# A change to a kernel

A Trainium2 kernel in raw Bass. Each change is traced through the code before it is run; then its result is given, and at the end why.

## The inputs

From the reference program:

~~~python
kernel_name = 'mk_flamingo_gated_d1_seqx_r8_ae8b08'
~~~

The reference program's inputs, by name, type and shape:

~~~text
x: float32 [128, 64, 128]
ctx_1024: float32 [128, 64, 128]
mask_BxS2_ik0: int32 [128, 64]
g_xattn: float32 [1]
g_ffn: float32 [1]
L0_xattn_WQ: float32 [128, 128]
L0_xattn_WK: float32 [128, 128]
L0_xattn_WV: float32 [128, 128]
L0_xattn_WO: float32 [128, 128]
L0_ffn_gate_w: float32 [8, 128]
L0_ffn_gate_b: float32 [8]
L0_ffn_w1: float32 [8, 128, 128]
L0_ffn_b1: float32 [8, 128]
L0_ffn_w3: float32 [8, 128, 128]
L0_ffn_b3: float32 [8, 128]
L0_ffn_w2: float32 [8, 128, 128]
L0_ffn_b2: float32 [8, 128]
L0_ffn_ws1: float32 [256, 128]
L0_ffn_bs1: float32 [256]
L0_ffn_ws3: float32 [256, 128]
L0_ffn_bs3: float32 [256]
L0_ffn_ws2: float32 [128, 256]
L0_ffn_bs2: float32 [128]
~~~

## The kernel

This version passes the check below. Parts that the changes do not touch are left out, as marked.

~~~python
import concourse.bass as bass
from concourse import mybir
from contextlib import ExitStack
BATCH, SEQ, DIM, HEADS = 128, 64, 128, 16
DK = DIM // HEADS
EXPERTS, INTER, TOPK, SHARED = 8, 128, 2, 256
TOKENS = BATCH * SEQ
TILE = 128
TILES = TOKENS // TILE
UT = 2
UNITS = TILES // UT
UTOK = UT * TILE
UB = UTOK // SEQ
HALF = SEQ // 2
NEG = -1.0e30
EPS = 1e-5
SCORE_SCALE = float(DK) ** -0.5
HG = 4
VW = 2 * DK + 2
VBUFS = 4
SETUP = 4 + 3 * 4 + 7
GROUP_UNITS = (4,) * 4 + (2,) * 3 + (1,) * 10
PER_STEP = 5
GT = UT * max(GROUP_UNITS)
RING = 12
ROW = DIM + 2
ETILE = 256
REGION = TOKENS + ETILE
SPARE = EXPERTS * REGION
ETILES = (TOPK * TOKENS // ETILE + EXPERTS - 1 + 1) // 2 * 2
SPARES = ETILES - TOPK * TOKENS // ETILE
PADS = EXPERTS + SPARES
WROW = 3 * INTER + 2 + DIM
EARLY = 5
UNSHARED = (0, 1, 5, 9, 13, 17, 21, 25, 29)
AHEAD = 3
SLOTS = 8
CG = 4
class Group:
    def __init__(self, k, first, units):
        self.k, self.first, self.units = k, first, units
        self.last = first + units - 1
        self.tiles = UT * units
        self.place = first % RING
        self.slots = slice(self.place * UT, (self.place + units) * UT)
        assert self.place + units <= RING
def all_groups():
    first, found = 0, []
    for k, units in enumerate(GROUP_UNITS):
        found.append(Group(k, first, units))
        first += units
    assert first == UNITS
    return found
GROUPS = all_groups()
GROUP_OF = [g for g in GROUPS for _ in range(g.units)]
ENDING = {g.last: g for g in GROUPS}
def rows_sent(u):
    return 16 * TOPK * UT * (u // RING + 1)
def copies_landed(g):
    return 16 * sum(1 for o in GROUPS if o.place == g.place and o.k <= g.k)
def is_unit(n):
    return 0 <= n < UNITS
class Links:
    def __init__(self, engine, sem):
        self.engine, self.sem, self.count = engine, sem, 0
    def done(self, ins):
        ins.then_inc(self.sem, 1)
        self.count += 1
    def wait(self, apart=False):
        if apart:
            wait_apart(self.engine, (self.sem, self.count))
        else:
            self.engine.wait_ge(self.sem, self.count)
def wait_apart(engine, *waits):
    for s, v in waits:
        engine.wait_ge(s, v)
    engine.nop(nofuse=True)
def spread(ap, axis, n):
    wide = ap.unsqueeze(axis)
    shape = list(wide.shape)
    shape[axis] = n
    return wide.broadcast_to(shape)
def build_program(nc, x, inputs_t, mask, attention_w, shared_w, experts, consts, dest_rows, pad_rows, out):
    f32, bf16, i32, u32 = mybir.dt.float32, mybir.dt.bfloat16, mybir.dt.int32, mybir.dt.uint32
    ALU, ACT, AX = mybir.AluOpType, mybir.ActivationFunctionType, mybir.AxisListType
    routed = nc.dram_tensor("routed_rows", [SPARE + SPARES * ETILE, ROW], f32, kind="Internal").ap()
    results = nc.dram_tensor("expert_results", [TOPK * TOKENS + PADS * ETILE, DIM], f32, kind="Internal").ap()
    ctx = ExitStack()
    with ctx:
        def sb(name, shape, dt=f32):
            return ctx.enter_context(nc.sbuf_tensor(name, shape, dt))
        def sem(name):
            return ctx.enter_context(nc.semaphore(name))
        X = sb("X", [128, TILES, DIM])
        X2T = sb("X2T", [128, TOKENS])
        CST = sb("CST", [128, consts.shape[1]])
        DEST = sb("DEST", [128, TOPK, TILES], i32)
        at = {}
        pos = 0
        for name, width in CONST_WIDTHS:
            at[name] = CST[:, pos:pos + width]
            pos += width
        ident, iota8, tri8, iota_pairs, CENTRE = (at[n] for n in ("ident", "iota8", "tri8", "iota_pairs", "centre"))
        IB = sb("IB", [128, 128], bf16)
        TRI = sb("TRI", [128, HALF], bf16)
        RANK = sb("RANK", [128, 128], bf16)
        ONES = sb("ONES", [128, 128], bf16)
        BASE = sb("BASE", [128, EXPERTS], bf16)
        TG = sb("TG", [128, 2])
        NM, MASKED = sb("NM", [128, TILES]), sb("MASKED", [128, TILES])
        CARRY = sb("CARRY", [128, EXPERTS], bf16)
        AW = sb("AW", [128, attention_w.shape[1]])
        WQ_IN, WK, WV, WO = (AW[:, i * DIM:(i + 1) * DIM] for i in range(4))
        GW, GB = AW[:, 4 * DIM:4 * DIM + EXPERTS], AW[:, 4 * DIM + EXPERTS:4 * DIM + 2 * EXPERTS]
        GATES = AW[:, 4 * DIM + 2 * EXPERTS:4 * DIM + 2 * EXPERTS + 2]
        WQ = sb("WQ", [128, DIM])
        SW = sb("SW", [128, shared_w.shape[1]])
        WS1, WS3 = SW[:, 0:SHARED], SW[:, SHARED:2 * SHARED]
        WS2 = SW[:, 2 * SHARED:2 * SHARED + SHARED // 128 * DIM].rearrange("p (c d) -> p c d", d=DIM)
        BS = SW[:, 2 * SHARED + SHARED // 128 * DIM:2 * SHARED + SHARED // 128 * DIM + 4].rearrange("p (w c) -> p w c", w=2)
        BS2 = SW[:, 2 * SHARED + SHARED // 128 * DIM + 4:]
        MI = sb("MI", [128, TILES], i32)
        (consts_in, weights_in, mask_in, dest_in, shared_in, gates_done, setup, wq_raw, wq_done) = (sem(n) for n in (
            "consts_in", "weights_in", "mask_in", "dest_in", "shared_in", "gates_done", "setup", "wq_raw", "wq_done"))
        BANKS = ctx.enter_context(nc.psum_tensor("BANKS", [128, 8, 512], f32))
        PS = [BANKS[:, i, :] for i in range(8)]
        with ExitStack() as own:
            def sa(name, shape, dt=f32):
                return own.enter_context(nc.sbuf_tensor(name, shape, dt))
            LATE = sa("LATE", [128, SLOTS * 2 * WROW])
            WB = LATE[:, :].rearrange("p (s t c) -> p s t c", s=SLOTS, t=2)
            wide = 2 * HEADS * SEQ
            PH = LATE[:, 0:wide].rearrange("p (a g c) -> p a g c", a=2, g=4)
            PL = LATE[:, wide:2 * wide].rearrange("p (a g h k) -> p a g h k", a=2, g=4, h=HG)
            KB = LATE[:, 2 * wide:3 * wide].rearrange("p (a h c) -> p a h c", a=2, h=HG)
            ST1, ST2 = sa("ST1", [128, UT, 6]), sa("ST2", [128, UT, 6])
            MV, RS, VE = sa("MV", [128, 2 * UT, 2]), sa("RS", [128, 2 * UT]), sa("VE", [128, 2 * UT])
            NB, NG = sa("NB", [128, UT]), sa("NG", [128, UT])
            RQ = sa("RQ", [128, 2, UT])
            HALFNEG, EPSV = (sa(n, [128, 2 * UT]) for n in ("HALFNEG", "EPSV"))
            XCT = sa("XCT", [128, 2, 2, UTOK])
            QK = sa("QK", [128, 3, UTOK])
            MX = sa("MX", [128, 2, 4, HG])
            PT = sa("PT", [128, 4, 512])
            VX = sa("VX", [128, VBUFS, 2, 2, HEADS // 2, VW])
            R = sa("R", [128, UT * 8, 2])
            A = sa("A", [128, UT, DIM])
            AT = sa("AT", [128, UTOK])
            LM = sa("LM", [128, GT, 2 * EXPERTS])
            I8 = sa("I8", [128, GT, 8], u32)
            OH = sa("OH", [128, GT, TOPK, EXPERTS], bf16)
            OHS = sa("OHS", [128, GT, EXPERTS], bf16)
            CNT = sa("CNT", [128, EXPERTS])
            NL = sa("NL", [128, GT, EXPERTS + TOPK])
            EX = sa("EX", [128, GT, EXPERTS + TOPK])
            Z, RZ = sa("Z", [128, GT]), sa("RZ", [128, GT])
            OP = sa("OP", [128, GT, TOPK, EXPERTS])
            PF = sa("PF", [128, GT, TOPK])
            IDX = sa("IDX", [128, TOPK, RING * UT], i32)
            STAGE = sa("STAGE", [128, TOPK, RING * UT, ROW])
            S, T, M0, M1 = PS[0:4], PS[4:6], PS[6], PS[7]
            SCORES = BANKS[:, 0:4, :].rearrange("p g (t h k) -> p g t h k", t=UT, h=HG)
            LOGITS, RANKS = T[1][:, UTOK:UTOK + UT * EXPERTS], T[1][:, UTOK + UT * EXPERTS:UTOK + UT * EXPERTS + GT * EXPERTS]
            LAST_WO, LAST_LOGITS, LAST_RANKS = (M1, T[1]), T[0][:, 0:UT * EXPERTS], M1[:, UTOK:UTOK + GT * EXPERTS]
            LAST_COUNT, LAST_XT = T[1][:, 0:EXPERTS], S[3][:, 0:UTOK]
# ... lines 166 to 179 left out
            CI, NTI, NTF = sa("CI", [128, EXPERTS], i32), sa("NTI", [128, EXPERTS], i32), sa("NTF", [128, EXPERTS])
            UPTO, INC, SKIP = sa("UPTO", [128, EXPERTS, EXPERTS]), sa("INC", [128, EXPERTS]), sa("SKIP", [128, EXPERTS])
            PAST, PSKIP = sa("PAST", [128, 2, EXPERTS]), sa("PSKIP", [128, 2, EXPERTS])
            EOF, ROF, RO2 = sa("EOF", [128, 2]), sa("ROF", [128, 2]), sa("RO2", [128, 2])
            META = sa("META", [128, 2, 2], i32)
            XB = sa("XB", [128, SLOTS, 2, 2, ROW])
            XTB = XCT[:, :, :, :].rearrange("p a b c -> p a (b c)")
            SG = sa("SG", [128, 2, ETILE])
            HT = sa("HT", [128, 2, 2, ETILE])
            YB = sa("YB", [128, 2, 2, DIM])
            YW = sa("YW", [128, 2, 2, 2, DIM])
            SGS = sa("SGS", [128, 2, UTOK])
            HS = sa("HS", [128, 2, 2, UTOK])
            ZB = sa("ZB", [128, UT, DIM])
            TX, H, SH, ZP, YP = PS[0], PS[1:3], PS[3:5], PS[5], PS[6:8]
            SH_EARLY = (PS[0:2], PS[2:4])
# ... lines 196 to 202 left out
            def run(step):
                for n in range(-2, UNITS):
                    step(n)
            END = UNITS - 1
            LAST = [GROUP_OF[END - 3 + k] for k in range(4)]
            assert all(g.units == 1 for g in LAST)
            def count(n, first, last):
                return min(max(n - first + 1, 0), last - first + 1)
            def turns(n):
                return count(n, 2, UNITS - 1)
            def t1_uses(n):
                return count(n, 2, UNITS - 1)
            def stats_taken(n):
                return count(n, -1, UNITS + 1)
            def tiles_of(u):
                return slice(u * UT, (u + 1) * UT)
            def slots_of(u):
                g = GROUP_OF[u]
                return range((u - g.first) * UT, (u - g.first + 1) * UT)
            def ring_of(u):
                return range(u % RING * UT, u % RING * UT + UT)
            def placing(n):
                return ENDING.get(n - 4)
            SP_PADS, ACT_PADS = (0, 2, 4, 6, 7), (1, 3, 5)
            def run_early(step):
                for m in range(EARLY + 1):
                    step(m)
            STEPS = ETILES // 2
            SHARED_STEPS = [n for n in range(STEPS) if n not in UNSHARED]
            assert len(SHARED_STEPS) == UNITS - EARLY
            WITHIN = "the expert's number is capped, and the lists and spare tiles hold every row that follows from the counts"
            def run_b(engine, step):
                for n in range(-1, STEPS + 1):
                    step(*(divmod(n, SLOTS) if n >= 0 else (0, -1)))
            def is_step(it, j):
                return 0 <= SLOTS * it + j < STEPS
            def has_shared(it, j):
                return SLOTS * it + j in SHARED_STEPS
            def shared_unit(it, j):
                return EARLY + SHARED_STEPS.index(SLOTS * it + j)
            def own_par(it, j):
                return shared_unit(it, j) % 2
            def later(it, j, m):
                return SLOTS * it + j >= m
            def slot(j):
                return j % SLOTS, j // SLOTS
            @block.sync
            def _(sp):
                def load_x(u):
                    sp.dma_start(X[:, tiles_of(u), :], x[:, tiles_of(u), :]).then_inc(x_in[u % 2], 16)
                def load_t(u):
                    sp.dma_start(XCT[:, u % 2, :, :], inputs_t[:, u * 2 * UTOK:(u + 1) * 2 * UTOK]).then_inc(t_in[u % 2], 16)
# ... lines 255 to 259 left out
                sp.dma_start(DEST[:, :, :], dest_rows).then_inc(dest_in, 16)
                sp.wait_ge(setup, SETUP)
                def step(n):
                    e, f, i, u, w, v = n + 2, n + 1, n, n - 1, n - 2, n - 3
# ... lines 264 to 277 left out
                def copy_rows(g):
                    sp.wait_ge(xn2_done, g.last + 1)
                    sp.dma_start(STAGE[:, 1, g.slots, 0:DIM], STAGE[:, 0, g.slots, 0:DIM]).then_inc(stage_in[g.place], 16)
# ... lines 281 to 290 left out
                def places_of(n):
                    return nc.values_load_multi_w_load_instructions(
                        META[n:n + 1, :, :], engines=[mybir.EngineType.SP], min_val=0,
                        max_val=SPARE + (SPARES - 1) * ETILE, skip_runtime_bounds_check_because=WITHIN)[1]
                def load_weights(b, places):
                    for p in range(2):
                        expert = nc.s_assert_within(places[2 * p + 1], 0, EXPERTS - 1, skip_runtime_bounds_check_because=WITHIN)
                        sp.dma_start(WB[:, b, p, :], experts[bass.ds(expert * 128, 128), :]).then_inc(tiles_in[b], 16)
                def load_rows(b, places):
                    for p in range(2):
                        sp.dma_start(XB[:, b, p, :, :], routed[bass.ds(places[2 * p], ETILE), :].rearrange("(p a) c -> p a c", a=2)).then_inc(tiles_in[b], 16)
# ... lines 302 to 309 left out
                def expert_step(it, j):
                    n = SLOTS * it + j
                    if not AHEAD <= n < STEPS:
                        return
                    b, turn = slot(j)
                    if n >= SLOTS:
                        sp.wait_ge(sent[b], 64 * (it + turn))
                    places = places_of(n)
                    load_weights(b, places)
                    load_rows(b, places)
                run_b(sp, expert_step)
            @block.tensor
            def _(pe):
                pe.wait_ge(consts_in, 16)
                pe.wait_ge(weights_in, 16)
                nc.tensor.matmul(M1[:, 0:DIM], CENTRE, WQ_IN, start=True, stop=True).then_inc(wq_raw, 1)
                pe.wait_ge(wq_done, 1)
                pe.wait_ge(setup, SETUP)
                def scores(i):
                    for g in range(4):
                        rows = slice(32 * g, 32 * g + 32)
                        nc.tensor.matmul(S[g].rearrange("p (c k) -> p c k", k=SEQ)[:, :, HALF:], IB[rows, :], spread(TRI[rows, :], 1, UT * HG),
                                         start=True, stop=False, tile_position=(32 * g, 0), skip_group_check=True)
                    for t in reversed(range(UT)):
                        for b in range(UB):
                            for g in range(4):
                                rows, cols = slice(32 * g, 32 * g + 32), slice(32 * b, 32 * b + 32)
                                k0 = 0 if t else HALF
                                last = nc.tensor.matmul(
                                    SCORES[cols, g, t, :, k0:], QK[rows, i % 2, t * TILE + 32 * b:t * TILE + 32 * b + 32],
                                    KB[rows, i % 2, :, SEQ * b:SEQ * b + SEQ - k0], start=False, stop=True, tile_position=(32 * g, 32 * b),
                                    skip_group_check=True)
                    last.then_inc(s_ready, 1)
                def turn(u, p, half):
                    for g in (2 * half, 2 * half + 1):
                        for c in range(2):
                            o = 256 * (g % 2) + 128 * c
                            if p is PH:
                                cols = PH[:, u % 2, g, 128 * c:128 * c + 128]
                            else:
                                cols = PL[:, u % 2, g, 2 * c:2 * c + 2, :]
                            last = nc.tensor.transpose(T[half][:, o:o + 128], cols, ident)
                    last.then_inc(t_ready, 1)
                def p_v(u, t):
                    for hp in range(HEADS // 2):
                        for b in range(UB):
                            q = slice(32 * b, 32 * b + 32)
                            o = 128 * (hp % 4) + 32 * b
                            c = (t * (HEADS // 2) + hp) * VW
                            last = nc.tensor.matmul(M0[q, c:c + VW], PT[:, 2 * (1 - t) + hp // 4, o:o + 32],
                                                    VX[:, u % VBUFS, b // 2, b % 2, hp, :], start=True, stop=True,
                                                    tile_position=(0, 32 * b), skip_group_check=True)
                    return last
                def ranks(g, RANKS=RANKS):
                    c = g.tiles * EXPERTS
                    nc.tensor.matmul(RANKS[:, 0:c], RANK[:, :], OHS[:, 0:g.tiles, :], start=True, stop=False)
                    nc.tensor.matmul(RANKS[:, 0:c], ONES[:, :], spread(BASE[:, :], 1, g.tiles), start=False, stop=False)
                    for t in range(g.tiles - 1):
                        nc.tensor.matmul(RANKS[:, (t + 1) * EXPERTS:c], ONES[:, :], spread(OHS[:, t, :], 1, g.tiles - 1 - t),
                                         start=False, stop=False)
                    return nc.tensor.matmul(RANKS[:, 0:c], ONES[:, :], spread(CARRY[:, :], 1, g.tiles), start=False, stop=True)
                def inner(banks, unit):
                    cols = X2T[:, bass.ds(unit * UTOK, UTOK)]
                    for c in range(2):
                        nc.tensor.matmul(banks[0][:, c * UTOK:(c + 1) * UTOK], WS1[:, c * 128:c * 128 + 128], cols, start=True, stop=True)
                    for c in range(2):
                        last = nc.tensor.matmul(banks[1][:, c * UTOK:(c + 1) * UTOK], WS3[:, c * 128:c * 128 + 128], cols,
                                                start=True, stop=True)
                    last.then_inc(sh_ready, 1)
                def inner_ahead(unit):
                    pe.wait_ge(sub_done, 2 * UNITS)
                    pe.wait_ge(x2t_out, unit + 1)
                    pe.wait_ge(shared_in, 16)
                    inner(SH_EARLY[unit], unit)
                def step(n):
# ... lines 385 to 401 left out
                    if is_unit(w):
                        pe.wait_ge(norm_done, w + 1)
                        for t in range(UT):
                            last = nc.tensor.transpose(M0[:, t * TILE:(t + 1) * TILE], A[:, t, :], ident)
                    if is_unit(v):
                        pe.wait_ge(xn2_done, v + 1)
                        for t, s in enumerate(ring_of(v)):
                            last = nc.tensor.transpose(M0[:, UTOK + t * TILE:UTOK + (t + 1) * TILE], STAGE[:, 0, s, 0:DIM], ident)
                    if is_unit(w) or is_unit(v):
                        last.then_inc(turned, 1)
                    if is_unit(e):
                        pe.wait_ge(t_in[e % 2], 16 * (e // 2 + 1))
                        if e >= 1:
                            pe.wait_ge(v_out, 4 * e)
                        nc.tensor.matmul(M1[:, 0:UTOK], WQ[:, :], XCT[:, e % 2, 0, :], start=True, stop=True)
                        nc.tensor.matmul(M1[:, UTOK:2 * UTOK], WK, XCT[:, e % 2, 1, :], start=True, stop=True).then_inc(qk_ready, 1)
                    if is_unit(u):
                        pe.wait_ge(exp_done, 2 * u + 2)
                        pe.wait_ge(filled, u + 1)
                        for half in range(2):
                            pe.wait_ge(pt_out, 4 * u + 1 + half)
                            turn(u, PL, half)
                    if is_unit(u):
                        if is_unit(w):
                            pe.wait_ge(at_out, w + 1)
                        if is_unit(v):
                            pe.wait_ge(x2t_out, v + 1)
                        pe.wait_ge(pt_out, 4 * u + 2)
                        pe.wait_ge(v_out, 4 * (u + 1))
# ... lines 431 to 437 left out
                    if is_unit(w):
                        pe.wait_ge(at_out, w + 1)
                        for t in range(UT):
                            last = nc.tensor.matmul(T[1][:, t * DIM:(t + 1) * DIM], AT[:, t * TILE:(t + 1) * TILE], WO, start=True,
                                                    stop=True)
                    if is_unit(v):
                        pe.wait_ge(x2t_out, v + 1)
                        for t in range(UT):
                            last = nc.tensor.matmul(LOGITS[:, t * EXPERTS:(t + 1) * EXPERTS],
                                                    X2T[:, v * UTOK + t * TILE:v * UTOK + (t + 1) * TILE], GW, start=True, stop=True)
                    if g or is_unit(w) or is_unit(v):
                        last.then_inc(t1_ready, 1)
                    if is_unit(u):
                        p_v(u, 0).then_inc(pv_ready, 1)
                    if is_unit(e):
                        pe.wait_ge(qk_out, e + 1)
                        for t in range(UT):
                            last = nc.tensor.matmul(M1[:, t * DIM:(t + 1) * DIM], XCT[:, e % 2, 1, t * TILE:(t + 1) * TILE], WV,
                                                    start=True, stop=True)
                        last.then_inc(v_ready, 1)
                run(step)
                def last_ranks(k):
                    g = LAST[k]
                    pe.wait_ge(oh_done, g.k + 1)
                    pe.wait_ge(carry_done, g.k)
                    ranks(g, LAST_RANKS).then_inc(ranks_ready, 1)
                def last_turn_a(u):
                    pe.wait_ge(norm_done, u + 1)
                    for t in range(UT):
                        last = nc.tensor.transpose(M0[:, t * TILE:(t + 1) * TILE], A[:, t, :], ident)
                    last.then_inc(a_turned, 1)
                def last_turn_x(u):
                    pe.wait_ge(xn2_done, u + 1)
                    for t, s in enumerate(ring_of(u)):
                        last = nc.tensor.transpose(LAST_XT[:, t * TILE:(t + 1) * TILE], STAGE[:, 0, s, 0:DIM], ident)
                    last.then_inc(x_turned, 1)
                def last_wo(u):
                    pe.wait_ge(at_out, u + 1)
                    for t in range(UT):
                        last = nc.tensor.matmul(LAST_WO[u - END + 1][:, t * DIM:(t + 1) * DIM], AT[:, t * TILE:(t + 1) * TILE], WO,
                                                start=True, stop=True)
                    last.then_inc(wo_ready, 1)
                def last_logits(u):
                    pe.wait_ge(x2t_out, u + 1)
                    for t in range(UT):
                        last = nc.tensor.matmul(LAST_LOGITS[:, t * EXPERTS:(t + 1) * EXPERTS],
                                                X2T[:, u * UTOK + t * TILE:u * UTOK + (t + 1) * TILE], GW, start=True, stop=True)
                    last.then_inc(logits_ready, 1)
                pe.wait_ge(exp_done, 2 * END + 1)
# ... lines 487 to 499 left out
                    turn(END, PL, half)
                pe.wait_ge(op_done, LAST[0].k + 1)
                last_wo(END - 1)
                pe.wait_ge(x2t_out, END - 1)
                pe.wait_ge(pt_out, 4 * END + 2)
                p_v(END, 1)
                pe.wait_ge(pt_out, 4 * END + 3)
                last_logits(END - 2)
                pe.wait_ge(pt_out, 4 * END + 4)
                p_v(END, 0).then_inc(pv_ready, 1)
                pe.wait_ge(resid, END)
                last_ranks(1)
                last_turn_a(END)
                last_wo(END)
                last_turn_x(END - 1)
                pe.wait_ge(lg_done, END - 1)
                last_logits(END - 1)
                inner_ahead(0)
                pe.wait_ge(op_done, LAST[1].k + 1)
                last_ranks(2)
                pe.wait_ge(x2t_out, END)
                last_turn_x(END)
                pe.wait_ge(lg_done, END)
                last_logits(END)
                inner_ahead(1)
                pe.wait_ge(op_done, LAST[2].k + 1)
                last_ranks(3)
                pe.wait_ge(resid, UNITS)
                for t in range(UT):
                    nc.tensor.matmul(LAST_COUNT, ONES[:, :], OHS[:, t, :], start=(t == 0), stop=False)
                nc.tensor.matmul(LAST_COUNT, ONES[:, :], CARRY[:, :], start=False, stop=True).then_inc(count_ready, 1)
                def outer(par):
                    for t in range(UT):
                        for c in range(2):
                            last = nc.tensor.matmul(ZP[:, t * DIM:(t + 1) * DIM], HS[:, par, c, t * TILE:(t + 1) * TILE],
                                                    WS2[:, c, :], start=(c == 0), stop=(c == 1))
                    last.then_inc(z_ready, 1)
                def early_step(m):
                    if 2 <= m < EARLY:
                        pe.wait_ge(hs_done, 2 * m - 2)
                        inner(SH_EARLY[m % 2], m)
                    if m >= 1:
                        pe.wait_ge(hs_done, 2 * m)
                        if m >= 2:
                            pe.wait_ge(zb_done, m - 1)
                        outer((m - 1) % 2)
                run_early(early_step)
                def expert_step(it, j):
                    n = SLOTS * it + j
                    if is_step(it, j):
# ... lines 550 to 552 left out
                        for p in range(2):
                            cols = XTB[:, j % 2, p * ETILE:(p + 1) * ETILE]
                            nc.tensor.matmul(H[p][:, 0:ETILE], WB[:, j % SLOTS, p, 0:128], cols, start=True, stop=True)
                            nc.tensor.matmul(H[p][:, ETILE:2 * ETILE], WB[:, j % SLOTS, p, 128:256], cols, start=True,
                                             stop=True).then_inc(h_ready, 1)
                    if has_shared(it, j):
                        m = shared_unit(it, j)
                        pe.wait_ge(hs_done, 2 * m)
                        inner(SH, m)
                    if is_step(it, j + 1):
# ... lines 563 to 566 left out
                        for p in range(2):
                            for a in range(2):
                                last = nc.tensor.transpose(TX[:, p * ETILE + a * 128:p * ETILE + a * 128 + 128],
                                                           XB[:, b, p, a, 0:DIM], ident)
                        last.then_inc(tx_ready, 1)
# ... lines 572 to 587 left out
            def _(act):
# ... lines 589 to 592 left out
                nc.scalar.activation(TG[:, :], GATES, ACT.Tanh).then_inc(gates_done, 1)
                act.wait_ge(setup, SETUP)
                def copy(dst, src):
                    return nc.scalar.activation(dst, src, ACT.Copy)
                def p_out(u, c):
                    act.wait_ge(t_ready, 4 * u + c + 1)
                    if c == 0 and u >= 1:
                        act.wait_ge(pv_ready, u)
                    copy(PT[:, c, :], T[c % 2][:, :]).then_inc(pt_out, 1)
                def soften(i):
                    act.wait_ge(rs_done, stats_taken(i - 1))
                    for t, p in ((1, PH[:, i % 2]), (0, PL[:, i % 2, :, :, 0:HALF])):
                        act.wait_ge(sub_done, 2 * i + 2 - t)
                        nc.scalar.activation(p, p, ACT.Exp, scale=RQ[:, i % 2, t:t + 1]).then_inc(exp_done, 1)
                def step(n):
# ... lines 608 to 615 left out
                    if is_unit(w):
                        act.wait_ge(turned, turns(n))
                        copy(AT[:, :], M0[:, 0:UTOK]).then_inc(at_out, 1)
                    if is_unit(v):
                        act.wait_ge(turned, turns(n))
                        copy(X2T[:, v * UTOK:(v + 1) * UTOK], M0[:, UTOK:2 * UTOK]).then_inc(x2t_out, 1)
                    if is_unit(e):
                        act.wait_ge(qk_ready, e + 1)
# ... lines 624 to 640 left out
                def normalise(w):
                    act.wait_ge(rs_done, stats_taken(w + 2))
                    act.wait_ge(resid, w + 1)
                    if w >= RING:
                        act.wait_ge(scattered[w % RING], rows_sent(w - RING))
                    for t, s in enumerate(ring_of(w)):
                        ins = nc.scalar.activation(STAGE[:, 0, s, 0:DIM], X[:, w * UT + t, :], ACT.Identity,
                                                   bias=NB[:, t:t + 1], scale=RS[:, UT + t:UT + t + 1])
                    ins.then_inc(xn2_done, 1)
                def exponents(g):
                    act.wait_ge(nl_done, g.k + 1)
                    nc.scalar.activation(EX[:, 0:g.tiles, :], NL[:, 0:g.tiles, :], ACT.Exp).then_inc(e_done, 1)
                def last_a_out(k):
                    act.wait_ge(a_turned, k + 1)
                    copy(AT[:, :], M0[:, 0:UTOK]).then_inc(at_out, 1)
                def last_x_out(v):
                    act.wait_ge(x_turned, v - END + 3)
                    copy(X2T[:, v * UTOK:(v + 1) * UTOK], LAST_XT).then_inc(x2t_out, 1)
# ... lines 659 to 674 left out
                def pad():
                    act.wait_ge(counts_known, 1)
                    for e in ACT_PADS:
                        rows = act.value_load(CI[0:1, e:e + 1], min_val=0, max_val=TOKENS)
                        act.dma_start(routed[bass.ds(rows + e * REGION, ETILE), :], pad_rows[e * ETILE:(e + 1) * ETILE, :]).then_inc(padded, 16)
                def gate(banks, m):
                    act.wait_ge(sh_ready, m + 1)
                    for c in range(2):
                        nc.scalar.activation(SGS[:, c, :], banks[0][:, c * UTOK:(c + 1) * UTOK], ACT.Silu,
                                             bias=BS[:, 0, c:c + 1]).then_inc(sgs_done, 1)
                def early_step(m):
                    if m < EARLY:
                        if m >= 1:
                            act.wait_ge(hs_done, 2 * m)
                        gate(SH_EARLY[m % 2], m)
                    if m == 1:
                        pad()
# ... lines 692 to 701 left out
                        if later(it, j, 3):
                            b, turn = slot(j - 3)
                            act.wait_ge(sent[b], 64 * (it + turn + 1))
                        for p in range(2):
                            act.wait_ge(yb_done, 2 * n - 1 + p)
                            for a in range(2):
                                nc.scalar.activation(YW[:, (j - 1) % 2, p, a, :], YB[:, p, a, :], ACT.Copy,
                                                     scale=XB[:, (j - 1) % SLOTS, p, a, DIM:DIM + 1]).then_inc(yw_done, 1)
                run_b(act, expert_step)
            @block.vector
            def _(dve):
                own_v = Links(dve, dve_own)
                nc.vector.memset(EPSV[:, :], EPS).then_inc(setup, 1)
                nc.vector.memset(HALFNEG[:, :], -0.5).then_inc(setup, 1)
                nc.vector.memset(CARRY[:, :], 0.0).then_inc(setup, 1)
                nc.vector.memset(KB[:, :, :, :], 0.0).then_inc(setup, 1)
                for p in range(VBUFS):
                    nc.vector.memset(VX[:, p].rearrange("p b t h c -> p (b t h c)"), 0.0).then_inc(setup, 1)
                wait_apart(dve, (setup, 4 + VBUFS))
                for p in range(VBUFS):
                    for j in range(2):
                        nc.vector.memset(VX[SEQ * j:SEQ * j + SEQ, p, :, :, :, 2 * DK + j:2 * DK + j + 1].rearrange("p b t h c -> p (b t h) c"),
                                         1.0).then_inc(setup, 1)
                dve.wait_ge(consts_in, 16)
                for dst, name in ((IB, "same_place"), (TRI, "tri"), (RANK, "rank"), (ONES, "ones"), (BASE, "base")):
                    nc.vector.tensor_copy(dst[:, :], at[name]).then_inc(setup, 1)
                dve.wait_ge(mask_in, 16)
                nc.vector.tensor_scalar(NM[:, :], MI[:, :], 0.0, SCORE_SCALE, ALU.is_equal, ALU.mult).then_inc(setup, 1)
                nc.vector.tensor_scalar(MASKED[:, :], MI[:, :], 0.0, None, ALU.not_equal).then_inc(setup, 1)
                dve.wait_ge(wq_raw, 1)
                nc.vector.tensor_copy(WQ[:, :], M1[:, 0:DIM]).then_inc(wq_done, 1)
                dve.wait_ge(gates_done, 1)
                def statistics(u, st, mv, done):
                    for t in range(UT):
                        last = nc.vector.bn_stats(st[:, t, :], X[:, u * UT + t, :])
                    own_v.done(last)
                    own_v.wait(apart=True)
                    for t in range(UT):
                        last = nc.vector.bn_aggr(mv[:, t, :], st[:, t, :])
                    last.then_inc(done, 1)
                def softmax_shift(i):
                    own_v.done(nc.vector.tensor_reduce(out=MX[:, 1], in_=SCORES[:, :, 1], axis=AX.X, op=ALU.max))
                    own_v.wait()
                    nc.vector.tensor_tensor(PH[:, i % 2].rearrange("p g (h k) -> p g h k", h=HG), SCORES[:, :, 1],
                                            spread(MX[:, 1], 3, SEQ), ALU.subtract).then_inc(sub_done, 1)
                    own_v.done(nc.vector.tensor_reduce(out=MX[:, 0], in_=SCORES[:, :, 0, :, HALF:], axis=AX.X, op=ALU.max))
                    own_v.wait()
                    nc.vector.tensor_tensor(PL[:, i % 2, :, :, 0:HALF], SCORES[:, :, 0, :, HALF:],
                                            spread(MX[:, 0], 3, HALF), ALU.subtract).then_inc(sub_done, 1)
                    nc.vector.tensor_copy(PL[:, i % 2, :, :, HALF:].rearrange("p g h k -> p (g h) k"),
                                          spread(spread(MASKED[:, i * UT:i * UT + 1], 1, HEADS), 3, HALF)).then_inc(filled, 1)
                def take_indices(g, RANKS=RANKS):
                    return nc.vector.tensor_tensor(OP[:, 0:g.tiles], OH[:, 0:g.tiles],
                                                   spread(RANKS[:, 0:g.tiles * EXPERTS].rearrange("p (t e) -> p t e", e=EXPERTS), 2, TOPK),
                                                   ALU.mult)
                def place(g):
# ... lines 758 to 764 left out
                    if g is not LAST[3]:
                        nc.vector.tensor_tensor(CARRY[:, :], CARRY[:, :], CNT[:, :], ALU.add).then_inc(carry_done, 1)
                    own_v.done(nc.vector.reciprocal(RZ[:, 0:n], Z[:, 0:n]))
                    dve.wait_ge(op_done, g.k + 1)
# ... lines 769 to 771 left out
                    nc.vector.scalar_tensor_tensor(
                        out=STAGE[:, :, g.slots, DIM].rearrange("p s t -> p t s"), in0=EX[:, 0:n, EXPERTS:], scalar=TG[:, 1:2],
                        in1=spread(RZ[:, 0:n], 2, TOPK), op0=ALU.mult, op1=ALU.mult).then_inc(w_done, 1)
                def choose_tiles(v):
                    slots = slots_of(v)
                    dve.wait_ge(lg_done, v + 1)
                    for s in slots:
                        ins = nc.vector.max(LM[:, s, EXPERTS:], LM[:, s, 0:EXPERTS])
                    own_v.done(ins)
                    own_v.wait()
                    for s in slots:
                        ins = nc.vector.max_index(I8[:, s, :], LM[:, s, EXPERTS:], LM[:, s, 0:EXPERTS])
                    own_v.done(ins)
                def choose(g):
                    n = g.tiles
                    nc.vector.tensor_tensor(NL[:, 0:n, :], LM[:, 0:n, 0:EXPERTS + TOPK],
                                            LM[:, 0:n, EXPERTS:EXPERTS + 1].broadcast_to([128, n, EXPERTS + TOPK]), ALU.subtract
                                            ).then_inc(nl_done, 1)
                    own_v.wait()
                    own_v.done(nc.vector.tensor_tensor(OH[:, 0:n], spread(spread(iota8, 1, TOPK), 1, n),
                                                       spread(I8[:, 0:n, 0:TOPK], 3, EXPERTS), ALU.is_equal))
                    own_v.wait()
                    nc.vector.tensor_tensor(OHS[:, 0:n, :], OH[:, 0:n, 0, :], OH[:, 0:n, 1, :], ALU.add).then_inc(oh_done, 1)
                def chain(ins):
                    own_v.done(ins)
                    own_v.wait()
# ... lines 798 to 815 left out
                def normalise_heads(u):
                    dve.wait_ge(pv_ready, u + 1)
                    heads = M0[:, 0:UT * 8 * VW].rearrange("p (h c) -> p h c", c=VW)
                    own_v.done(nc.vector.reciprocal(R[:, :, :], heads[:, :, 2 * DK:VW]))
                    own_v.wait()
                    nc.vector.tensor_tensor(
                        A[:, :, :].rearrange("p t (h j c) -> p (t h) j c", j=2, c=DK),
                        heads[:, :, 0:2 * DK].rearrange("p h (j c) -> p h j c", j=2), spread(R[:, :, :], 3, DK),
                        ALU.mult).then_inc(norm_done, 1)
                def last_place(k):
                    g = LAST[k]
                    dve.wait_ge(ranks_ready, k + 1)
                    take_indices(g, LAST_RANKS).then_inc(op_done, 1)
                    place(g)
                def last_residual(w):
                    dve.wait_ge(wo_ready, w - END + 2)
                    rows = X[:, tiles_of(w), :]
                    nc.vector.scalar_tensor_tensor(
                        out=rows, in0=LAST_WO[w - END + 1][:, 0:UTOK].rearrange("p (t d) -> p t d", t=UT), scalar=TG[:, 0:1],
                        in1=rows, op0=ALU.mult, op1=ALU.add).then_inc(resid, 1)
                    wait_apart(dve, (resid, w + 1), (rs_done, stats_taken(w + 1)))
                    statistics(w, ST2, MV[:, UT:], stat2)
                def last_choose(v):
                    dve.wait_ge(logits_ready, v - END + 3)
                    s = slots_of(v)
                    nc.vector.tensor_tensor(LM[:, s.start:s.stop, 0:EXPERTS], LAST_LOGITS.rearrange("p (t e) -> p t e", t=UT),
                                            spread(GB, 1, UT), ALU.add).then_inc(lg_done, 1)
                    choose_tiles(v)
                    choose(GROUP_OF[v])
                def step(n):
# ... lines 846 to 857 left out
                    if is_unit(v):
                        s = slots_of(v)
                        nc.vector.tensor_tensor(LM[:, s.start:s.stop, 0:EXPERTS], LOGITS.rearrange("p (t e) -> p t e", t=UT),
                                                spread(GB, 1, UT), ALU.add).then_inc(lg_done, 1)
                    if is_unit(w):
                        rows = X[:, tiles_of(w), :]
# ... lines 864 to 891 left out
                def shared_inner(banks, m, par):
                    for c in range(2):
                        dve.wait_ge(sgs_done, 2 * m + c + 1)
                        nc.vector.scalar_tensor_tensor(out=HS[:, par, c, :], in0=banks[1][:, c * UTOK:(c + 1) * UTOK], scalar=BS[:, 1, c:c + 1],
                                                       in1=SGS[:, c, :], op0=ALU.add, op1=ALU.mult).then_inc(hs_done, 1)
                def shared_result(m, has_former):
                    dve.wait_ge(z_ready, m + 1)
                    if has_former:
                        dve.wait_ge(x_done, m)
                    nc.vector.tensor_tensor(ZB[:, :, :], ZP[:, 0:UT * DIM].rearrange("p (t d) -> p t d", t=UT),
                                            spread(BS2, 1, UT), ALU.add).then_inc(zb_done, 1)
                    dve.wait_ge(zb_done, m + 1)
                    here = X[:, bass.ds(m * UT, UT), :]
                    nc.vector.scalar_tensor_tensor(out=here, in0=ZB[:, :, :], scalar=TG[:, 1:2], in1=here, op0=ALU.mult,
                                                   op1=ALU.add).then_inc(x_done, 1)
                def early_step(m):
                    if m < EARLY:
                        if m >= 2:
                            dve.wait_ge(z_ready, m - 1)
                        shared_inner(SH_EARLY[m % 2], m, m % 2)
                    if m >= 1:
                        shared_result(m - 1, m >= 2)
                run_early(early_step)
                def expert_step(it, j):
# ... lines 916 to 926 left out
                    if later(it, j, 1):
                        for p in range(2):
# ... lines 929 to 931 left out
                            nc.vector.tensor_tensor(YB[:, p, :, :], YP[p][:, 0:2 * DIM].rearrange("p (a d) -> p a d", a=2),
                                                    spread(WB[:, (j - 1) % SLOTS, p, 386:386 + DIM], 1, 2), ALU.add).then_inc(yb_done, 1)
                        if has_shared(it, j - 1):
                            shared_result(shared_unit(it, j - 1), True)
                run_b(dve, expert_step)
            @block.gpsimd
            def _(pool):
                own_p = Links(pool, pool_own)
                pool.wait_ge(dest_in, 16)
                pool.wait_ge(setup, SETUP)
                queue = []
                def scatter(g, s, t):
                    nc.gpsimd.indirect_dma_start(
                        routed[:, :], bass.IndirectOffsetOnAxis(ap=IDX[:, s, g.slots.start + t:g.slots.start + t + 1], axis=0),
                        STAGE[:, s, g.slots.start + t, :], None).then_inc(scattered[g.place + t // UT], 16)
                def set_places(v):
                    nc.gpsimd.tensor_copy(STAGE[:, :, ring_of(v).start:ring_of(v).stop, DIM + 1].bitcast(i32),
                                          DEST[:, :, tiles_of(v)]).then_inc(stage_dest, 1)
# ... lines 950 to 975 left out
                def add_group(g):
                    queue.extend((g, s, t) for t in range(g.tiles) for s in range(TOPK))
                def send(count):
                    for _ in range(min(len(queue), count)):
                        o, s, t = queue.pop(0)
                        if (s, t) == (0, 0):
                            wait_apart(pool, (stage_dest, o.last + 1), (stage_in[o.place], copies_landed(o)), (w_done, o.k + 1), (idx_done, o.k + 1))
                        scatter(o, s, t)
                def step(n):
                    if is_unit(n + 1) or is_unit(n - 2):
                        scale(n)
                    if placing(n):
                        add_group(placing(n))
                    send(PER_STEP)
# ... lines 990 to 1002 left out
                def expert_step(it, j):
                    if not later(it, j, 1):
                        return
                    b, turn = slot(j - 1)
                    n = SLOTS * it + j - 1
                    for p in range(2):
                        for a in range(2):
                            wait_apart(pool, (yw_done, 4 * n + 2 * p + a + 1))
                            nc.gpsimd.indirect_dma_start(
                                results[:, :], bass.IndirectOffsetOnAxis(ap=XB[:, b, p, a, DIM + 1:DIM + 2].bitcast(i32), axis=0),
                                YW[:, b % 2, p, a, :], None).then_inc(sent[b], 16)
# ... lines 1014 to 1016 left out
        with ExitStack() as own:
            NB = 4
            YC = own.enter_context(nc.sbuf_tensor("YC", [128, NB, TOPK, CG, DIM], f32))
            YSUM = own.enter_context(nc.sbuf_tensor("YSUM", [128, NB, CG, DIM], f32))
# ... lines 1021 to 1024 left out
            CSTEPS = TILES // CG
            def run_c(engine, body):
                for n in range(CSTEPS):
                    body(n // NB, n % NB, n < NB)
            @block.sync
            def _(sp):
                def body(it, b, first):
                    n = it * NB + b
                    if not first:
                        sp.wait_ge(ysum_done, n - NB + 1)
                    for s in range(TOPK):
                        sp.dma_start(YC[:, b, s, :, :], y_tiles[s, :, bass.ds(n * CG, CG), :]).then_inc(y_in[b], 16)
                run_c(sp, body)
            @block.vector
            def _(dve):
                def body(it, b, first):
                    n = it * NB + b
                    dve.wait_ge(y_in[b], 32 * (it + 1))
                    if not first:
                        dve.wait_ge(out_ready, n - NB + 1)
                    nc.vector.tensor_tensor(YSUM[:, b, :, :], YC[:, b, 0, :, :], YC[:, b, 1, :, :], ALU.add).then_inc(ysum_done, 1)
                    dve.wait_ge(ysum_done, n + 1)
                    here = X[:, bass.ds(n * CG, CG), :]
                    nc.vector.tensor_tensor(here, here, YSUM[:, b, :, :], ALU.add).then_inc(out_ready, 1)
                run_c(dve, body)
            @block.scalar
            def _(act):
                def body(it, b, first):
                    n = it * NB + b
                    act.wait_ge(out_ready, n + 1)
                    act.dma_start(out[:, bass.ds(n * CG, CG), :], X[:, bass.ds(n * CG, CG), :]).then_inc(stored, 16)
                run_c(act, body)
                act.wait_ge(stored, 16 * CSTEPS)
CONST_WIDTHS = (("ident", 128), ("same_place", 128), ("iota8", EXPERTS), ("tri8", EXPERTS * EXPERTS), ("iota_pairs", 2), ("tri", HALF), ("rank", 128),
                ("ones", 128), ("base", EXPERTS), ("centre", DIM))
def shape_constants(np):
    p = np.arange(128)
    tables = {
        "ident": np.eye(128),
        "same_place": p[:, None] % HALF == p[None, :] % HALF,
        "iota8": np.tile(np.arange(EXPERTS), (128, 1)),
        "tri8": np.tile((np.arange(EXPERTS)[None, :] <= np.arange(EXPERTS)[:, None]).reshape(1, -1), (128, 1)),
# ... lines 1067 to 1078 left out
def by_halves(a):
    return a.reshape(UNITS, UB, UT, HALF, -1).transpose(0, 2, 1, 3, 4)
def kernel(**inputs):
# ... lines 1082 to 1084 left out
    def w(name):
        return np.asarray(inputs["L0_ffn_" + name])
# ... lines 1087 to 1094 left out
    def on_rows(a):
        return np.broadcast_to(np.asarray(a).reshape(1, -1), (128, np.asarray(a).size))
    def by_partition(a):
        return a.reshape(SHARED // 128, 128, -1).transpose(1, 0, 2).reshape(128, -1)
    def heads_apart(a):
        return np.asarray(a).reshape(DIM, HEADS // HG, HG, DK).transpose(0, 1, 3, 2).reshape(DIM, DIM)
# ... lines 1101 to 1112 left out
    for name, a in arrays.items():
        a = np.ascontiguousarray(np.asarray(a))
        feed["in_" + name] = a
        args[name] = nc.dram_tensor("in_" + name, a.shape, mybir.dt.from_np(a.dtype), kind="ExternalInput").ap()
    args["out"] = nc.dram_tensor("out", (TILE, TILES, DIM), mybir.dt.float32, kind="ExternalOutput").ap()
# ... lines 1118 to 1122 left out
~~~

## The check

Each version is built for the chip and then run in the instruction-level simulator with its race detector on. The run must end, and the outputs must be finite and agree with the reference within bounds. A version can fail by a data race, a semaphore race, a deadlock, NaN or inf, wrong values, a read of memory that it has not written, or a refusal by the build. The simulator fills memory that was never written with NaN and refuses most reads of bytes that still belong to an earlier tile.

## Change 1, to the kernel above

~~~diff
--- before.py
+++ after.py
@@ -109,6 +109,7 @@
         TG = sb("TG", [128, 2])
         NM, MASKED = sb("NM", [128, TILES]), sb("MASKED", [128, TILES])
         CARRY = sb("CARRY", [128, EXPERTS], bf16)
+        IDLE, idle_ready = sb("IDLE", [128, EXPERTS], bf16), sem("idle_ready")
         AW = sb("AW", [128, attention_w.shape[1]])
         WQ_IN, WK, WV, WO = (AW[:, i * DIM:(i + 1) * DIM] for i in range(4))
         GW, GB = AW[:, 4 * DIM:4 * DIM + EXPERTS], AW[:, 4 * DIM + EXPERTS:4 * DIM + 2 * EXPERTS]
@@ -320,9 +321,15 @@
                 run_b(sp, expert_step)
             @block.tensor
             def _(pe):
+                def keep_busy(bank, times):
+                    for _ in range(times):
+                        nc.tensor.matmul(bank[0:EXPERTS, :], IDLE[:, :], spread(IDLE[:, :], 1, 512 // EXPERTS), start=True, stop=True)
+                pe.wait_ge(idle_ready, 1)
+                keep_busy(S[0], 11)
                 pe.wait_ge(consts_in, 16)
                 pe.wait_ge(weights_in, 16)
                 nc.tensor.matmul(M1[:, 0:DIM], CENTRE, WQ_IN, start=True, stop=True).then_inc(wq_raw, 1)
+                keep_busy(S[0], 5)
                 pe.wait_ge(wq_done, 1)
                 pe.wait_ge(setup, SETUP)
                 def scores(i):
@@ -415,6 +422,8 @@
                             pe.wait_ge(v_out, 4 * e)
                         nc.tensor.matmul(M1[:, 0:UTOK], WQ[:, :], XCT[:, e % 2, 0, :], start=True, stop=True)
                         nc.tensor.matmul(M1[:, UTOK:2 * UTOK], WK, XCT[:, e % 2, 1, :], start=True, stop=True).then_inc(qk_ready, 1)
+                        if e < UT:
+                            keep_busy(S[0], 3)
                     if is_unit(u):
                         pe.wait_ge(exp_done, 2 * u + 2)
                         pe.wait_ge(filled, u + 1)
@@ -455,6 +464,8 @@
                             last = nc.tensor.matmul(M1[:, t * DIM:(t + 1) * DIM], XCT[:, e % 2, 1, t * TILE:(t + 1) * TILE], WV,
                                                     start=True, stop=True)
                         last.then_inc(v_ready, 1)
+                        if e < UT:
+                            keep_busy(S[0], 3)
                 run(step)
                 def last_ranks(k):
                     g = LAST[k]
@@ -509,6 +520,7 @@
                 p_v(END, 0).then_inc(pv_ready, 1)
                 pe.wait_ge(resid, END)
                 last_ranks(1)
+                keep_busy(T[1], 8)
                 last_turn_a(END)
                 last_wo(END)
                 last_turn_x(END - 1)
@@ -528,6 +540,7 @@
                 for t in range(UT):
                     nc.tensor.matmul(LAST_COUNT, ONES[:, :], OHS[:, t, :], start=(t == 0), stop=False)
                 nc.tensor.matmul(LAST_COUNT, ONES[:, :], CARRY[:, :], start=False, stop=True).then_inc(count_ready, 1)
+                keep_busy(M0, 16)
                 def outer(par):
                     for t in range(UT):
                         for c in range(2):
@@ -711,6 +724,7 @@
             @block.vector
             def _(dve):
                 own_v = Links(dve, dve_own)
+                nc.vector.memset(IDLE[:, :], 0.0).then_inc(idle_ready, 1)
                 nc.vector.memset(EPSV[:, :], EPS).then_inc(setup, 1)
                 nc.vector.memset(HALFNEG[:, :], -0.5).then_inc(setup, 1)
                 nc.vector.memset(CARRY[:, :], 0.0).then_inc(setup, 1)
~~~

### Trace

1. Hunks, in order.
   - New SBUF tensor `IDLE` [128, 8] bf16 and semaphore `idle_ready`, both opened in the outer context.
   - PE start: `keep_busy` is defined, waits on `idle_ready`, then 11 matmuls into S[0] (PS[0]), partitions 0-7; 5 more after the `wq_raw` matmul.
   - PE `step`: 3 matmuls into S[0] after the QK projection when e < 2.
   - PE `step`: 3 more into S[0] after the V projection when e < 2.
   - PE tail: 8 into T[1] (PS[5]) after `last_ranks(1)`.
   - PE tail: 16 into M0 (PS[6]) after the LAST_COUNT group.
   - DVE: a memset of `IDLE`, incrementing `idle_ready`, as its first instruction.

2. Space and lifetime. `IDLE` costs 16 bytes per partition. The printed outer tensors come to about 76.9 KB (X and X2T 32768 each, the rest about 11.4 KB). The printed inner ones come to about 124 KB (LATE 32896, STAGE 24960, XB 16640, VX 9216, PT 8192 and smaller). The total of about 201 KB stands against about 208 KiB usable. The margin exceeds 11 KB, and 16 bytes do not consume it. Because `IDLE` belongs to the outer context, no inner tensor shares its bytes.

3. Operand shapes. `IDLE[:, :]` as stationary has K=128, M=8. `spread(IDLE[:, :], 1, 64)` gives [128, 64, 8], which is 512 moving columns. The output `bank[0:EXPERTS, :]` is [8, 512] fp32, exactly 2048 bytes, one bank. Both inputs are bf16 in SBUF. The repeated-view shape with a flat output is also what `ranks` uses: `RANKS[:, 0:c]` against `spread(BASE[:, :], 1, g.tiles)`. It fits the one-bank rule in the Trainium skill's PSUM page and starts at partition 0, so it is column tile 0.

4. Is `IDLE` written before it is read? `nc.vector.memset(IDLE[:, :], 0.0).then_inc(idle_ready, 1)` writes all 128 x 8 elements; PE runs `pe.wait_ge(idle_ready, 1)` before the first filler. The increment sits on the memset itself, so it signals completion. There is one increment and one wait value, hence no ambiguity. The memset waits for nothing, so PE cannot be stuck here. `setup` counts stay unchanged: the new memset does not increment `setup`, so SETUP still matches. The result is zeros, finite.

5. Start fillers in S[0], 11 and 5. Does anything else touch PS[0]? The DVE copy that meets the five is `tensor_copy(WQ[:, :], M1[:, 0:DIM])`, which reads PS[7]. The banks differ, so no collision. `wq_raw` is attached to the M1 matmul before the five, so `wq_done` still arrives and the fillers only delay PE.

6. Fillers in `step`. The loop begins at n=-2 (e=0), then n=-1 (e=1), then n=0 (e=2, no filler). Could scores(0) already be in S[0] at n=-1, with DVE reading it? The line that calls `scores` is left out. The unpacked name is `i = n`, as printed in the sync step, and `scores(i)`, `soften(i)` and `softmax_shift(i)` take that name. `soften(i)` waits `rs_done >= stats_taken(i - 1)`, which is i+1: for i=0, one statistics pass, taken at n=-1. That fits softening at step n=i. QK has parity slots for scores, and the e=n+2 copy reuses the slot of unit n, which also fits scores(n) in step n. Were scores called with f=n+1, the n=-1 fillers would overwrite live scores in partitions 0-7 and race with DVE. The printed names speak against it, but this rests partly on unseen lines.

7. Given scores(0) at n=0, what do the fillers leave behind? They leave zeros in partitions 0-7 and written bits for all 512 columns of quadrant 0. The first matmul for g=0 uses `IB[rows, :]` (M=128) with `start=True`. By the PSUM page this clears the bits of the whole 2 KiB bank over all four quadrants, then writes the HALF: columns. The t=1 scores with `start=False` overwrite columns 0:HALF and add onto the triangle mask. No stale bit survives from the fillers. The DVE read waits for scores through `s_ready`, issued after the fillers on PE, whose matmuls complete in program order.

8. Is the M1 data safe across the QK fillers? `qk_ready` is on the second M1 matmul, and ACT reads M1 (PS[7]) while PE writes PS[0]. After V, `v_ready` likewise precedes the fillers. Different banks throughout.

9. T[1] fillers. Who last used PS[5]? `turn(END, PL, 1)` wrote it and ACT read it through `p_out` with c%2 = 1, the latest being c=3. PE has `pe.wait_ge(pt_out, 4 * END + 4)` before `p_v(END, 0)`, so all four copies are complete. The in-loop DVE reads of T[1] (projection, LOGITS, RANKS) precede the last residuals; PE then holds at `pe.wait_ge(resid, END)`, which covers the residual of unit END-1. The PL turn also had to reuse this same bank before then.

10. Is anything live in T[1] at that point? `LAST_WO = (M1, T[1])`: END-1 used index 0, M1. `last_wo(END)` uses T[1] but comes after the fillers, with start=True per tile. `LAST_LOGITS` is in T[0], `LAST_RANKS` in M1, and LAST_COUNT comes much later. While the eight fillers run, DVE can be in `last_place(1)` reading M1, or `normalise_heads(END)` reading M0. Neither is PS[5], so nothing is overwritten or collided with.

11. M0 fillers. The readers of PS[6] were `normalise_heads(END)`, then ACT's `copy(AT[:, :], M0[:, 0:UTOK])`. `last_wo(END)` waited `at_out >= END + 1`, so that copy ended. PE passed `norm_done >= END + 1` in `last_turn_a(END)`. The in-loop X2T copies from M0 are for units up to END-3, and `pe.wait_ge(x2t_out, END)` covers them. The last X turns live in S[3], the counts in T[1], the last ranks in M1.

12. Next users after the M0 fillers. `outer` writes ZP = PS[5]; the early inner products use PS[0:4]; YP[0] = PS[6] belongs to the expert steps, later on PE. The YP matmul flags are left out, but the bank already carried written bits from earlier transposes and P·V products, so full-column filler bits matter only if YP lacked a clearing start. `count_ready` sits before the fillers, so the DVE read of T[1] overlaps only PS[6] writes.

13. Accumulation groups. The LAST_COUNT group is closed by `stop=True` before the M0 fillers. `last_ranks(1)` is closed before the T[1] fillers, and in another bank. Every filler is its own start and stop, so none leaves a group open.

14. Weighing. No added wait can block, no live bank is hit, and every input is initialised. The riskiest access is the S[0] filler at n=-1, since the scores call is unseen. It is closed, as far as printed text goes, by `i = n` with `if e < UT`, which stops the fillers before n=0, and by the clearing start in `scores`. The next riskiest, the T[1] fillers, is closed by `pe.wait_ge(pt_out, 4 * END + 4)` and `pe.wait_ge(resid, END)`. The forecast is that the version passes.

Verdict before the run: it passes the check (chance of passing: 88 in 100).

### Result

The version passed the check. It also gave the right result on a Trainium2 chip.

## Why change 1 passed

A near version failed with a data race:

~~~text
RaceCondition: Single-core race (core 0)
WRITE(CARRY) without proper synchronization with prior op READ(CARRY) which is PE instruction #4211, but this WRITE is only synchronized with PE instructions through #4203.
Prior Instruction I-6653 :  PE Matmult out=[dt.float32@BANKS_set+2560:[[4096, 8], [1, 512]]] in=[dt.bfloat16@CARRY_set:[[8, 128], [0, 64], [1, 8]], dt.bfloat16@CARRY_set:[[8, 128], [1, 8]]] start_tensor_calc=True stop_tensor_calc=True tile_size=(128, 32) tile_position=(0, 0) 
[cut]
~~~

From that version to this one:

~~~diff
--- before.py
+++ after.py
@@ -110,4 +110,5 @@
         NM, MASKED = sb("NM", [128, TILES]), sb("MASKED", [128, TILES])
         CARRY = sb("CARRY", [128, EXPERTS], bf16)
+        IDLE, idle_ready = sb("IDLE", [128, EXPERTS], bf16), sem("idle_ready")
         AW = sb("AW", [128, attention_w.shape[1]])
         WQ_IN, WK, WV, WO = (AW[:, i * DIM:(i + 1) * DIM] for i in range(4))
@@ -323,6 +324,6 @@
                 def keep_busy(bank, times):
                     for _ in range(times):
-                        nc.tensor.matmul(bank[0:EXPERTS, :], CARRY[:, :], spread(CARRY[:, :], 1, 512 // EXPERTS), start=True, stop=True)
-                pe.wait_ge(setup, 3)
+                        nc.tensor.matmul(bank[0:EXPERTS, :], IDLE[:, :], spread(IDLE[:, :], 1, 512 // EXPERTS), start=True, stop=True)
+                pe.wait_ge(idle_ready, 1)
                 keep_busy(S[0], 11)
                 pe.wait_ge(consts_in, 16)
@@ -724,4 +725,5 @@
             def _(dve):
                 own_v = Links(dve, dve_own)
+                nc.vector.memset(IDLE[:, :], 0.0).then_inc(idle_ready, 1)
                 nc.vector.memset(EPSV[:, :], EPS).then_inc(setup, 1)
                 nc.vector.memset(HALFNEG[:, :], -0.5).then_inc(setup, 1)
~~~

The easiest place to break is `keep_busy(T[1], 8)`, directly after `last_ranks(1)`. That call increments `ranks_ready` on its last matmul. In `last_place(1)` the DVE waits `ranks_ready`, then `place(g)` runs `nc.vector.tensor_tensor(CARRY[:, :], CARRY[:, :], CNT[:, :], ALU.add)`. No printed wait there covers the fillers issued after that increment.

The near version's fillers read `CARRY`. Its message names a PE matmul on `CARRY` writing at BANKS+2560, and 2560 / 512 = 5, which is T[1]. The write is synchronized through #4203 while the read is #4211, a gap of eight: exactly the eight fillers. That the write is the add in `place` is likely, as the cut message does not show it.

Here `keep_busy` reads `IDLE[:, :]`. Its only printed writer is `nc.vector.memset(IDLE[:, :], 0.0).then_inc(idle_ready, 1)`, and PE waits on that before the first filler. No later write exists to race with. The rule, from the message, is that a write must be ordered after every earlier read, including reads issued after the last signalling instruction. The fillers' outputs are protected separately, in T[1] by `pe.wait_ge(pt_out, 4 * END + 4)` and `pe.wait_ge(resid, END)`.

The trace in hindsight. Step 4 decided the operand side, showing `IDLE` written before it is read, and steps 9 to 11 the bank side. The trace never said outright that nothing rewrites `IDLE` after the fillers begin. Step 10 saw that "DVE can be in `last_place(1)`" beside the eight fillers, but examined only the banks, not what `place` writes in SBUF. Steps 6 and 12 rested on left-out lines: where `scores` is called, and the flags of the YP matmuls. The pass settles that neither breaks this version in the check; the separate chip run gave the right result.

To carry over. When filler matmuls are added after the instruction that carries a semaphore increment, check who later writes their input tensor as well as their output bank, because waits on that increment do not cover them.
